# A change to a kernel

A Trainium2 kernel in Tile for eight cores. Each change is traced through the code before it is run; then its result is given, and at the end why.

## The inputs

From the reference program:

~~~python
kernel_name = 'mk_adj_resnorm_d2_adj_r2_4d058d'
~~~

The reference program's inputs, by name, type and shape, before any split over the cores:

~~~text
x: bfloat16 [3327, 256]
adj: bfloat16 [3327, 3327]
L0_gnn_Wks: bfloat16 [8, 256, 64]
L0_gnn_Wqs: bfloat16 [8, 256, 64]
L0_gnn_Wvs: bfloat16 [8, 256, 64]
L0_gnn_Wo: bfloat16 [8, 64, 256]
L1_gnn_W_sa: bfloat16 [256, 256]
L1_gnn_a_sa: bfloat16 [1, 512]
L1_gnn_W_gcnb: bfloat16 [256, 256]
L1_gnn_b_gcnb: bfloat16 [256]
L1_gnn_Wa: bfloat16 [1, 512]
L1_gnn_ba: bfloat16 [1]
L1_gnn_Wb: bfloat16 [1, 512]
L1_gnn_bb: bfloat16 [1]
~~~

## The kernel

This version passes the check below.

~~~python
import concourse.bass as bass
from concourse import mybir
F32 = mybir.dt.float32
BF = mybir.dt.bfloat16
ACTF = mybir.ActivationFunctionType
ALU = mybir.AluOpType
RG = [list(range(8))]
N = 3327
D = 256
Q = 416
NT = 26
EYE = 1.0078125
EB = 22
POOL_MASKS = (3, 7, 11, 15, 19, 23)
LO, HI = 1e-20, 1e30
FE = mybir.ALL_ENGINES
QB = [(0, 128), (128, 128), (256, 128), (384, 32)]
def input_shard_spec():
    return {}
def kernel(tc, ins, outs):
    nc = tc.nc
    x, adj, out = ins["x"], ins["adj"], outs[0]
    Wq, Wk, Wv, Wo = (ins["L0_gnn_W" + s] for s in ("qs", "ks", "vs", "o"))
    pool = tc.sbuf_pool(name="sb", bufs=1)
    psp = tc.psum_pool(name="ps", bufs=1)
    epool = tc.sbuf_pool(name="ep", bufs=1)
    with pool as sb, psp as ps, epool as ep:
        sched = tc.manual_schedule()
        sched.__enter__()
        pid = nc.sync.partition_id()
        pidv = nc.vector.partition_id()
        xq = sb.tile([128, 3, D], BF, name="xq")
        xq3 = sb.tile([32, D], BF, name="xq3")
        wq = sb.tile([128, 2, 8, 64], BF, name="wq")
        wk = sb.tile([128, 2, 8, 64], BF, name="wk")
        wv = sb.tile([128, 2, 8, 64], BF, name="wv")
        wo = sb.tile([128, 4, D + 8], BF, name="wo")
        xl = sb.tile([128, 2, D], BF, name="xl")
        arow = [(sb, ep)[k // 2].tile([104, 3328], BF, tag=("z", "u")[k // 2], bufs=2, name=f"arow{k}") for k in range(4)]
        arow3 = sb.tile([32, 3328], BF, tag="t3", name="arowl")
        blk = sb.tile([128, 3, 128], BF, name="blk")
        last = (pid * 2911 + 6) // 7 + 415
        def load_w(eng, w, src, h0, h1):
            for c in range(2):
                eng.dma_start(out=w[:, c, h0:h1], in_=src[h0:h1, c * 128:(c + 1) * 128, :].rearrange("h p k -> p h k"))
        for k in range(4):
            nc.vector.memset(arow[k][:, N:3328], 0.0)
        nc.vector.memset(arow3[:, N:3328], 0.0)
        load_w(nc.scalar, wk, Wk, 0, 2)
        load_w(nc.scalar, wv, Wv, 0, 2)
        nc.sync.dma_start(out=xq[:], in_=x[bass.ds(pid * Q, 384), :].rearrange("(b p) d -> p b d", p=128))
        nc.sync.dma_start(out=xq3[0:31, :], in_=x[bass.ds(pid * Q + 384, 31), :])
        nc.sync.dma_start(out=xq3[31:32, :], in_=x[bass.ds(last, 1), :])
        def load_adj(k):
            n = 103 if k == 3 else 104
            nc.sync.dma_start(out=arow[k][0:n, 0:N], in_=adj[bass.ds(pid * Q + 104 * k, n), :])
        load_adj(0)
        load_adj(1)
        ident = sb.tile([128, 128], BF, name="ident")
        eyec = sb.tile([128, 128], BF, name="eyec")
        ones = sb.tile([128, 128], BF, name="ones")
        identf = sb.tile([128, 128], F32, name="identf")
        epst = sb.tile([128, 1], F32, name="epst")
        s_all = sb.tile([128, 4, 13], F32, name="s_all")
        nc.gpsimd.memset(ident[:], 0.0)
        nc.gpsimd.affine_select(out=ident[:], in_=ident[:], pattern=[[-1, 128]], compare_op=ALU.not_equal, fill=1.0, base=0, channel_multiplier=1)
        load_w(nc.gpsimd, wq, Wq, 0, 2)
        for r in range(8):
            n = 31 if r == 7 else 32
            nc.gpsimd.dma_start(out=xl[(r % 4) * 32:(r % 4) * 32 + n, r // 4, :], in_=x[Q * r + 384:Q * r + 384 + n, :])
        nc.gpsimd.dma_start(out=xl[127:128, 1, :], in_=x[N - 1:N, :])
        nc.vector.memset(ones[:], 1.0)
        nc.vector.memset(epst[:], 1e-5)
        mhalf = sb.tile([128, 1], F32, name="mhalf")
        nc.vector.memset(mhalf[:], -0.5)
        warm = sb.tile([128, 1], BF, name="warm")
        nc.scalar.activation(warm[:], epst[:], ACTF.Exp)
        nc.vector.tensor_scalar_mul(eyec[:], ident[:], EYE)
        nc.vector.tensor_copy(identf[:], ident[:])
        sel = sb.tile([128, 2], F32, name="sel")
        sel4 = sb.tile([128, 1], F32, name="sel4")
        for h in range(2):
            nc.vector.tensor_tensor(out=sel[:, h:h + 1], in0=identf[:, 32 * h:32 * h + 1], in1=identf[:, 64 + 32 * h:65 + 32 * h], op=ALU.add)
        nc.vector.tensor_tensor(out=sel4[:], in0=sel[:, 0:1], in1=sel[:, 1:2], op=ALU.add)
        def spsum(dt=F32, n=512, name="s"):
            return ps.tile([128, 2, n], dt, tag="s", bufs=3, name=name)
        flip = [0]
        def bank(dt=F32, name="bk"):
            flip[0] ^= 1
            return ps.tile([128, 512 if dt == F32 else 1024], dt, tag=("o", "sm")[flip[0]], bufs=1, name=name)
        def cp(eng, dst, src):
            (eng.copy if eng is nc.scalar else eng.tensor_copy)(dst, src)
        wps = bank(name="warmps")
        for i in range(34):
            nc.tensor.matmul(wps[:, 0:128], lhsT=ones[:], rhs=ones[:], start=True, stop=True)
        xqT = sb.tile([128, 2, Q], BF, name="xqT")
        xlT = sb.tile([128, 2, D], BF, name="xlT")
        for c in range(2):
            pt = spsum(BF, 1024)
            for b in range(3):
                nc.tensor.transpose(pt[:, 0, 128 * b:128 * b + 128], xq[:, b, 128 * c:128 * c + 128], ident[:])
            nc.tensor.transpose(pt[:, 0, 384:416], xq3[:, 128 * c:128 * c + 128], ident[0:32, 0:32])
            cp((nc.vector, nc.scalar)[c], xqT[:, c, :], pt[:, 0, 0:Q])
        qTs = sb.tile([128, 4, Q], BF, name="qT")
        qT = [qTs[:, p] for p in range(4)]
        kvs = [sb.tile([128, 768], BF, name=f"kvs{p}") for p in range(4)]
        kvs0 = kvs[0]
        kv = sb.tile([128, 4, 8, 768], BF, name="kv")
        kvg = [kv[:, p] for p in range(4)]
        kl = sb.tile([128, 4, D], BF, name="kl")
        vl = sb.tile([128, 4, D], BF, name="vl")
        def proj(dst, w, p, src, n, eng):
            t = bank()
            for c in range(2):
                nc.tensor.matmul(t[:, 0:n], lhsT=w[:, c, 2 * p:2 * p + 2, :].rearrange("p h k -> p (h k)"), rhs=src[:, c, 0:n], start=(c == 0), stop=(c == 1))
            cp(eng, dst, t[:, 0:n])
        proj(kvs0[:, 0:384], wk, 0, xqT, 384, nc.vector)
        t = bank()
        for b in range(3):
            for c in range(2):
                nc.tensor.matmul(t[:, 128 * b:128 * b + 128], lhsT=xqT[:, c, 128 * b:128 * b + 128], rhs=wv[:, c, 0:2].rearrange("p h k -> p (h k)"), start=(c == 0), stop=(c == 1))
        cp(nc.scalar, kvs0[:, 384:768], t[:, 0:384])
        cc_cm = tc.collective(replica_groups=RG, shared_outs=kvg, sems=5)
        cc = cc_cm.__enter__()
        incs = []
        def bc(i, dst, src, pat="R p f -> S p R f"):
            incs.append((i, cc.remote_dma_broadcast_einops(dst, src, remote_sem=cc.sems[i], repeat=pat), dst))
        bc(0, kvg[0][:, :, 0:384], kvs0[:, 0:384])
        bc(1, kvg[0][:, :, 384:768], kvs0[:, 384:768])
        nc.vector.tensor_copy(arow[2][0:1, 0:1], kvs0[0:1, 767:768])
        load_adj(2)
        load_adj(3)
        nc.sync.dma_start(out=arow[3][103:104, 0:N], in_=adj[bass.ds(last, 1), :])
        for w, src in ((wk, Wk), (wv, Wv), (wq, Wq)):
            load_w(nc.sync, w, src, 2, 8)
        nc.sync.dma_start(out=arow3[0:31, 0:N], in_=adj[bass.ds(pid * Q + 384, 31), :])
        nc.sync.dma_start(out=arow3[31:32, 0:N], in_=adj[bass.ds(last, 1), :])
        for b in range(3):
            nc.sync.dma_start(out=blk[:, b, :], in_=adj[bass.ds(pid * Q + 128 * b, 128), bass.ds(pid * Q + 128 * b, 128)])
        nc.sync.dma_start(out=wo[:, :, 0:D], in_=Wo[:, :, :].flatten().rearrange("(c p o) -> p c o", p=128, o=D))
        wsa = sb.tile([128, 2, D], BF, name="wsa")
        wgb = sb.tile([128, 2, 258], BF, name="wgb")
        asab = sb.tile([128, 2, D], BF, name="asab")
        w8 = sb.tile([128, 2, 8], BF, name="w8")
        w4, w4l = w8[:, :, 0:4], w8[:, :, 4:8]
        brow = sb.tile([1, 258], BF, name="brow")
        nc.sync.dma_start(out=wsa[:], in_=ins["L1_gnn_W_sa"][:, :].rearrange("(c p) o -> p c o", p=128))
        nc.sync.dma_start(out=wgb[:, :, 0:256], in_=ins["L1_gnn_W_gcnb"][:, :].rearrange("(c p) o -> p c o", p=128))
        with nc.allow_non_contiguous_dma(reason="small vectors"):
            for i, w in enumerate(("Wa", "Wb")):
                v = ins["L1_gnn_" + w][0, :].rearrange("(s c p) -> p s c", p=128, c=2)
                nc.sync.dma_start(out=wgb[:, :, 256 + i], in_=v[:, 0, :])
                nc.sync.dma_start(out=w4[:, :, 2 + i], in_=v[:, 1, :])
        nc.sync.dma_start(out=asab[:].rearrange("p a b -> p (a b)"), in_=ins["L1_gnn_a_sa"][0:1, :].to_broadcast([128, 512]))
        nc.sync.dma_start(out=brow[:, 0:256], in_=ins["L1_gnn_b_gcnb"][:].rearrange("(a b) -> a b", a=1))
        nc.sync.dma_start(out=brow[:, 256:257], in_=ins["L1_gnn_ba"][:].rearrange("(a b) -> a b", a=1))
        nc.sync.dma_start(out=brow[:, 257:258], in_=ins["L1_gnn_bb"][:].rearrange("(a b) -> a b", a=1))
        blk3 = sb.tile([32, 128], BF, name="blk3")
        svT = sb.tile([128, 4, 128], BF, name="svT")
        aT = sb.tile([128, NT, Q], BF, name="aT")
        al = sb.tile([104, 4, 2, 128], BF, name="al")
        def eye(k, eng):
            own = arow[k][:, bass.ds(pidv * Q + 104 * k, 104)]
            nc.vector.tensor_tensor(out=own, in0=own, in1=eyec[0:104, 0:104], op=ALU.max)
            eng.tensor_copy(al[:, k].rearrange("p j (r c) -> p (j r) c", c=32), arow[k][:].rearrange("p (r c) -> p r c", c=Q)[:, :, 384:416])
        def transpose_adj(k, engs, gs=(0, 1, 2)):
            for g in gs:
                pt = bank(BF, "pa")
                ts = list(range(9 * g, min(9 * g + 9, NT)))
                for i, t in enumerate(ts):
                    c0 = (t // 3) * Q + (t % 3) * 128
                    src = arow[k][:, c0:c0 + 128] if t < 24 else al[:, k, t - 24, :]
                    nc.tensor.transpose(pt[:, 104 * i:104 * i + 104], src, ident[0:104, 0:104])
                cp(engs[g], aT[:, ts[0]:ts[-1] + 1, 104 * k:104 * k + 104], pt[:, 0:104 * len(ts)].rearrange("p (a b) -> p a b", b=104))
        ats = sb.tile([128, 4, Q], BF, name="at")
        at = [ats[:, p] for p in range(4)]
        def kT(p, t):
            if t < 24:
                return kvg[p][:, t // 3, (t % 3) * 128:(t % 3) * 128 + 128]
            return kl[:, p, (t - 24) * 128:(t - 24) * 128 + 128]
        def vt(p, t):
            if t < 24:
                return kvg[p][:, t // 3, 384 + (t % 3) * 128:512 + (t % 3) * 128]
            return vl[:, p, (t - 24) * 128:(t - 24) * 128 + 128]
        acc = {}
        es = {}
        def qk(p, t):
            s = spsum(name="sc")
            for h in range(2):
                r = slice(64 * h, 64 * h + 64)
                nc.tensor.matmul(s[:, h, 0:Q], lhsT=kT(p, t)[r, :], rhs=qT[p][r, :], start=True, stop=True)
            e = es[p, t] = ep.tile([128, 2, Q], BF, tag="e", bufs=EB, name="e")
            nc.scalar.activation(e[:], s[:, :, 0:Q], ACTF.Exp, scale=0.125)
        def mask(p, t):
            e = es[p, t]
            (nc.gpsimd if p * NT + t in POOL_MASKS else nc.vector).tensor_tensor(out=e[:], in0=e[:], in1=aT[:, t:t + 1, :].to_broadcast([128, 2, Q]), op=ALU.mult)
        def av(p, t):
            if t == 0:
                acc[p] = (ps.tile([128, 512], F32, tag="o", bufs=1, name="o"), ps.tile([128, 512], F32, tag="sm", bufs=1, name="sm"))
            v = vt(p, t)
            for h in range(2):
                r = slice(64 * h, 64 * h + 64)
                nc.tensor.matmul(acc[p][0][r, 0:Q], lhsT=v[:, r], rhs=es[p, t][:, h, :], start=(t == 0), stop=(t == NT - 1))
            if t == NT - 1:
                if p < 3:
                    oS = ep.tile([128, Q], F32, tag="oS", bufs=1, name="oS")
                    nc.vector.tensor_copy(oS[:], acc[p][0][:, 0:Q])
                else:
                    oS = acc[p][0]
                nrm.setdefault(p, {})["o"] = oS
        def sums(p, t):
            for h in range(2):
                g = 32 * h + 64 * (t % 2)
                nc.tensor.matmul(acc[p][1][g:g + 32, 0:Q], lhsT=ones[:, 0:32], rhs=es[p, t][:, h, :], start=(t < 2), stop=(t >= NT - 2), tile_position=(0, g))
            if t == NT - 1:
                smT = ep.tile([128, 13, 32], F32, tag="smS", bufs=1, name="smT")
                nrm.setdefault(p, {})["s"] = smT
                nc.vector.transpose(smT[:].rearrange("p a b -> p (a b)"), acc[p][1][:, 0:Q])
        nrm = {}
        def norm_s(p, other=None):
            smT = nrm[p]["s"]
            for g in range(4):
                h = 32 * (g // 2)
                nc.vector.tensor_tensor(out=s_all[32 * g:32 * g + 32, p, :], in0=smT[h:h + 32, :, 0], in1=smT[64 + h:96 + h, :, 0], op=ALU.add)
            rr = ep.tile([128, 13], F32, tag="rr", bufs=2, name="rr")
            nc.vector.reciprocal(rr[:], s_all[:, p, :])
            if other is not None:
                other()
            rp = ep.tile([128, 512], F32, tag="rp", bufs=1, name="rp")
            nrm[p]["r"] = rp
            nc.vector.transpose(rp[:, 0:Q].rearrange("p (a b) -> p a b", b=32), rr[:].unsqueeze(2).to_broadcast([128, 13, 32]))
        def norm(p):
            norm_s(p)
            nc.vector.tensor_tensor(out=at[p], in0=nrm[p]["o"][:], in1=nrm[p]["r"][:, 0:Q], op=ALU.mult)
        eye(0, nc.gpsimd)
        transpose_adj(0, (nc.scalar, nc.vector, nc.scalar))
        proj(qT[0], wq, 0, xqT, Q, nc.vector)
        eye(1, nc.gpsimd)
        transpose_adj(1, (nc.vector, nc.scalar, nc.vector))
        for i, inc, dst in incs:
            cc.wait_inc(cc.sems[i], inc, acquire=[dst])
        def xl_t():
            pt = bank(BF)
            for c in range(2):
                for j in range(2):
                    nc.tensor.transpose(pt[:, 256 * c + 128 * j:256 * c + 128 * j + 128], xl[:, j, 128 * c:128 * c + 128], ident[:])
            nc.vector.tensor_copy(xlT[:].rearrange("p a b -> p (a b)"), pt[:, 0:512])
        def mm(out, lhsT, rhs):
            for c in range(2):
                nc.tensor.matmul(out, lhsT=lhsT(c), rhs=rhs(c), start=(c == 0), stop=(c == 1))
        def w2(w, p):
            return lambda c: w[:, c, 2 * p:2 * p + 2, :].rearrange("p h k -> p (h k)")
        def kv_proj(p):
            t = spsum()
            mm(t[:, 0, 0:384], w2(wk, p), lambda c: xqT[:, c, 0:384])
            for b in range(3):
                mm(t[:, 1, 128 * b:128 * b + 128], lambda c: xqT[:, c, 128 * b:128 * b + 128], w2(wv, p))
            nc.vector.tensor_copy(kvs[p][:].rearrange("p (a b) -> p a b", b=384), t[:, :, 0:384])
        def ql_proj(p):
            t = spsum()
            if p:
                mm(t[:, 0, 0:Q], w2(wq, p), lambda c: xqT[:, c, :])
            mm(t[:, 1, 0:256], w2(wk, p), lambda c: xlT[:, c, :])
            for j in range(2):
                mm(t[:, 1, 256 + 128 * j:384 + 128 * j], lambda c: xlT[:, c, 128 * j:128 * j + 128], w2(wv, p))
            if p:
                nc.vector.tensor_copy(qT[p], t[:, 0, 0:Q])
            nc.vector.tensor_copy(kl[:, p, :], t[:, 1, 0:256])
            nc.vector.tensor_copy(vl[:, p, :], t[:, 1, 256:512])
        def eye_t(k, g):
            if g == 0:
                eye(k, nc.gpsimd)
            transpose_adj(k, (nc.vector,) * 3, (g,))
        def send(p):
            bc(p + 1, kvg[p], kvs[p][:])
            i, inc, dst = incs[-1]
            cc.wait_inc(cc.sems[i], inc, acquire=[dst])
        tiles = [(p, t) for p in range(4) for t in range(NT)]
        fill = {0: [xl_t], 2: [lambda: ql_proj(0)],
                7: [lambda: eye_t(2, 0)], 8: [lambda: eye_t(2, 1)], 9: [lambda: eye_t(2, 2)],
                10: [lambda: eye_t(3, 0), lambda: masks(3)], 11: [lambda: eye_t(3, 1), lambda: masks(6)], 12: [lambda: eye_t(3, 2), lambda: masks(9)],
                13: [lambda: masks(12)], 16: [lambda: kv_proj(1), lambda: send(1)]}
        sfill = {3: [lambda: ql_proj(1)], 4: [lambda: kv_proj(2), lambda: send(2)], 5: [lambda: ql_proj(2), lambda: small()], 6: [lambda: (lambda: norm(0))],
                 8: [lambda: kv_proj(3), lambda: send(3), lambda: cc_cm.__exit__(None, None, None)], 9: [lambda: ql_proj(3)], 11: [lambda: (lambda: norm(1))], 12: [lambda: ex.update(woT=small_w())],
                 13: [lambda: small_t(), lambda: small_x(ex["woT"])], 15: [lambda: (lambda: norm(2))]}
        srg = sb.tile([128, 8, 3], F32, name="srg")
        srd = nc.dram_tensor("srd", [256, 1], F32)
        x1d = nc.dram_tensor("x1d", [256, D], BF)
        ex = {}
        def open_x1():
            ex["x1g"] = [ep.tile([128, 8, D], BF, tag="u", bufs=2, name=f"x1g{b}") for b in range(2)] + [sb.tile([128, 8, D], BF, tag="t3", name="x1g2")]
            ex["cm"] = tc.collective(replica_groups=RG, shared_outs=[srg[:], *(g[:] for g in ex["x1g"]), srd[:, :], x1d[:, :]], sems=6)
            ex["cc"] = ex["cm"].__enter__()
        def bcx(i, dst, src, pat="R p f -> S p R f"):
            c = ex["cc"]
            inc = c.remote_dma_broadcast_einops(dst, src, remote_sem=c.sems[i], repeat=pat)
            c.wait_inc(c.sems[i], inc, acquire=[dst])
        masked = [0]
        def masks(hi):
            for i in range(masked[0], min(hi, len(tiles))):
                mask(*tiles[i])
            masked[0] = hi
        wlr = sb.tile([128, 2, 2], F32, name="wlr")
        junk = sb.tile([128, D], F32, name="junk")
        wlf = sb.tile([128, 2, 2], F32, name="wlf")
        wsum = sb.tile([128, 4], F32, name="wsum")
        wof = sb.tile([128, 4, 4], F32, name="wof")
        def small():
            a3 = arow3[:].rearrange("p (r c) -> p r c", c=Q)
            nc.vector.tensor_copy(blk3[:].rearrange("p (r c) -> p r c", c=32), a3[:, bass.ds(pidv // 4 * 4, 4), 384:416])
            g = nc.gpsimd
            for c in range(2):
                for i in range(2):
                    g.tensor_tensor(out=junk[:], in0=wsa[:, c, :], in1=asab[:, i, :], op=ALU.mult)
                    n = D
                    while n > 1:
                        n //= 2
                        o = junk[:, 0:n] if n > 1 else wlr[:, c, i:i + 1]
                        g.tensor_tensor(out=o, in0=junk[:, 0:n], in1=junk[:, n:2 * n], op=ALU.add)
            g.tensor_copy(w4[:, :, 0:2], wlr[:])
            g.memset(w4l, 0.0)
            g.tensor_tensor(out=wlf[:], in0=wlr[:], in1=w4[:, :, 0:2], op=ALU.subtract)
            g.tensor_copy(w4l[:, :, 0:2], wlf[:])
        def small_w():
            pt = spsum(BF, 1024, "pw")
            for c in range(2):
                for p in range(4):
                    nc.tensor.transpose(pt[:, 0, 512 * c + 128 * p:512 * c + 128 * p + 128], wo[:, p, 128 * c:128 * c + 128], ident[:])
            woT = ep.tile([128, 8, 128], BF, tag="rp", bufs=1, name="woT")
            nc.vector.tensor_copy(woT[:].rearrange("p a b -> p (a b)"), pt[:, 0, :])
            return woT
        def small_x(woT):
            t = spsum(name="wx")
            for p in range(5):
                k = 0
                for c in range(2):
                    for w in (w4, w4l):
                        nc.tensor.matmul(t[:, 0, 4 * p:4 * p + 4], lhsT=(woT[:, 4 * c + p, :] if p < 4 else ones[:]), rhs=w[:, c, :], start=(k == 0), stop=(k == 3))
                        k += 1
            nc.vector.tensor_copy(wof[:].rearrange("p a b -> p (a b)"), t[:, 0, 0:16])
            nc.vector.tensor_copy(wsum[:], t[:, 0, 16:20])
            nc.vector.tensor_copy(wo[:, :, D:D + 4], wof[:])
            nc.vector.tensor_tensor(out=wof[:], in0=wof[:], in1=wo[:, :, D:D + 4], op=ALU.subtract)
            nc.vector.tensor_copy(wo[:, :, D + 4:D + 8], wof[:])
        def small_t():
            pt = spsum(BF, 1024, "pa")
            for b in range(3):
                nc.tensor.transpose(pt[:, 0, 128 * b:128 * b + 128], blk[:, b, :], ident[:])
            nc.tensor.transpose(pt[:, 0, 384:416], blk3[:], ident[0:32, 0:32])
            nc.vector.tensor_copy(svT[:].rearrange("p a b -> p (a b)")[:, 0:Q], pt[:, 0, 0:Q])
        counts = [0, 0, 6, 6, 6, 8, 6, 6, 6, 4, 4, 6, 6, 6, 8, 8, 8]
        nxt = 0
        for j, n in enumerate(counts):
            group = tiles[nxt:nxt + n]
            nxt += n
            def scores(lo, hi):
                for i in range(lo, min(hi, len(tiles))):
                    qk(*tiles[i])
                    for f in fill.get(i, ()):
                        f()
            scores(6 * j, 6 * j + 3)
            for a in group:
                av(*a)
            scores(6 * j + 3, 6 * j + 5)
            later = [f() for f in sfill.get(j, ())]
            scores(6 * j + 5, 6 * j + 6)
            for a in group:
                sums(*a)
            if j >= 2:
                masks(6 * j + 6)
            for f in later:
                if callable(f):
                    f()
            if j == 14:
                open_x1()
        def yp(b):
            return (ya, yb)[b // 2][0:QB[b][1], b % 2, 0:D]
        def y_mm(y, b, first, ps_):
            q0, n = QB[b]
            y = y[0:n, b % 2, 0:D + 8]
            for p in ps_:
                nc.tensor.matmul(y, lhsT=at[p][:, q0:q0 + n], rhs=wo[:, p, :], start=(p == 0), stop=(p == 3))
                if p == 0:
                    nc.tensor.matmul(y[:, 0:D], lhsT=ident[0:n, 0:n], rhs=(xq[:, b, :] if b < 3 else xq3[:]), start=False, stop=False)
                    for c in range(2):
                        nc.tensor.matmul(y[:, D:D + 8], lhsT=xqT[:, c, q0:q0 + n], rhs=w8[:, c, :], start=False, stop=False)
        ok = sb.tile([128, 53], F32, name="ok")
        okb = sb.tile([128, 1], BF, name="okb")
        bad = sb.tile([1, 1], mybir.dt.int32, name="bad")
        sv = s_all[:].rearrange("p a b -> p (a b)")
        def check_lo(lo, hi):
            nc.vector.tensor_scalar(out=ok[:, lo:hi], in0=sv[:, lo:hi], scalar1=LO, scalar2=None, op0=ALU.is_ge)
        def check_hi(lo, hi):
            nc.vector.scalar_tensor_tensor(out=ok[:, lo:hi], in0=sv[:, lo:hi], scalar=HI, in1=ok[:, lo:hi], op0=ALU.is_le, op1=ALU.mult)
        check_lo(0, 39)
        check_hi(0, 39)
        nc.vector.tensor_reduce(out=ok[:, 52:53], in_=ok[:, 0:39], op=ALU.min, axis=mybir.AxisListType.X)
        qk(3, 24)
        qk(3, 25)
        for i in range(94, 98):
            av(*tiles[i])
        masks(len(tiles))
        for i in (98, 99):
            av(*tiles[i])
        for i in range(94, 100):
            sums(*tiles[i])
        ya = spsum(name="ya")
        y_mm(ya, 0, True, range(3))
        for i in range(100, 104):
            sums(*tiles[i])
        for i in range(100, 104):
            av(*tiles[i])
        mv = [sb.tile([128, 4, 2], F32, name=f"mv{i}") for i in range(2)]
        for m in mv:
            nc.vector.memset(m[:], 1.0)
        rs = [sb.tile([128, 4], F32, name=f"rs{i}") for i in range(2)]
        nm = [sb.tile([128, 4], F32, name="nm")]
        x1f = sb.tile([128, 4, D], F32, tag="z", bufs=2, name="x1f")
        x1b = sb.tile([128, 4, D], BF, name="x1b")
        x1l = sb.tile([128, 2, D], BF, name="x1l")
        srl = sb.tile([128, 2], F32, name="srl")
        sx = sb.tile([128, 4, 4], F32, name="sx")
        lr = ep.tile([128, 4, 128], F32, tag="rp2", bufs=1, name="lr")
        x1g = ex["x1g"]
        def ln_apply(k, d, z, b, n, eng):
            if eng is nc.scalar:
                nc.scalar.activation(d, z, ACTF.Identity, scale=rs[k][0:n, b:b + 1], bias=nm[k][0:n, b:b + 1])
            else:
                eng.tensor_scalar(out=d, in0=z, scalar1=mv[k][0:n, b, 0:1], scalar2=rs[k][0:n, b:b + 1], op0=ALU.subtract, op1=ALU.mult)
        nc.scalar.activation(warm[:], epst[:], ACTF.Sqrt)
        st = ps.tile([128, 512], F32, tag="sm", bufs=1, name="st")
        QF = (0, 128, 256, 288)
        fp = spsum(name="fp")
        yb = spsum(name="yb")
        norm_s(3, lambda: check_lo(39, 52))
        check_hi(39, 52)
        def at3(b):
            q0, n = QB[b]
            nc.vector.tensor_tensor(out=at[3][:, q0:q0 + n], in0=acc[3][0][:, q0:q0 + n], in1=nrm[3]["r"][:, q0:q0 + n], op=ALU.mult)
        def stats0(bs, other=None):
            sts = {b: ep.tile([128, 6], F32, tag="st", bufs=4, name="st") for b in bs}
            for b in bs:
                nc.vector.bn_stats(sts[b][0:QB[b][1], :], yp(b))
            if other is not None:
                other()
            for b in bs:
                n = QB[b][1]
                nc.vector.bn_aggr(mv[0][0:n, b, :], sts[b][0:n, :])
        def rstd0():
            r = rs[0][:]
            nc.scalar.activation(r, mv[0][:, :, 1], ACTF.Sqrt, bias=epst[:])
            nc.scalar.activation(warm[:], epst[:], ACTF.Exp)
            t = ep.tile([128, 4, 4], F32, tag="st2", bufs=1, name="t")
            mu = mv[0][:, :, 0].unsqueeze(1).to_broadcast([128, 4, 4])
            nc.vector.tensor_tensor(out=t[:], in0=wsum[:].unsqueeze(2).to_broadcast([128, 4, 4]), in1=mu, op=ALU.mult)
            for k, op in ((0, ALU.subtract), (4, ALU.add)):
                lo = D + k
                nc.vector.tensor_tensor(out=t[:, :, 0:2], in0=ya[:, :, lo:lo + 4].rearrange("p b i -> p i b"), in1=t[:, :, 0:2], op=op)
                nc.vector.tensor_tensor(out=t[:, :, 2], in0=yb[:, 0, lo:lo + 4], in1=t[:, :, 2], op=op)
                nc.vector.tensor_tensor(out=t[0:32, :, 3], in0=yb[0:32, 1, lo:lo + 4], in1=t[0:32, :, 3], op=op)
                if k == 0:
                    nc.vector.reciprocal(r, r)
                    nc.vector.scalar_tensor_tensor(out=nm[0][:], in0=mv[0][:, :, 0], scalar=-1.0, in1=r, op0=ALU.mult, op1=ALU.mult)
            nc.vector.tensor_tensor(out=sx[:], in0=t[:], in1=r.unsqueeze(1).to_broadcast([128, 4, 4]), op=ALU.mult)
        def fallback():
            top = sb.tile([128, 2, Q], F32, tag="t2", name="top")[:]
            fb = sb.tile([128, 2, 2, Q], F32, tag="z", bufs=2, name="fb")
            sm, mb = fb[:, 0], fb[:, 1]
            bias = ep.tile([128, 1, Q], F32, tag="e", bufs=EB, name="bias")
            e = ep.tile([128, 2, Q], BF, tag="e", bufs=EB, name="fe")
            mx = ep.tile([128, 4], F32, tag="rr", bufs=2, name="mx")
            mxr = ep.tile([128, 4, 128], F32, tag="rp", bufs=1, name="mxr")
            tp, o, den = yb, acc[3][0], st
            qc = ep.tile([128, 1, Q], BF, tag="e", bufs=EB, name="qc")
            kc = ep.tile([128, 2, 128], BF, tag="e", bufs=EB, name="kc")
            def masked_scores(p, t):
                if isinstance(t, tuple):
                    r, b = t
                    src = kv[:, bass.ds(p, 1), bass.ds(r, 1), :].rearrange("p a r (c n) -> p (a r c) n", c=2)
                    nc.scalar.copy(kc[:], src[:, :, 128 * b:128 * b + 128])
                    a = aT[:, bass.ds(r * 3 + b, 1), :]
                else:
                    for i, w in enumerate((kl, vl)):
                        nc.scalar.copy(kc[:, i:i + 1, :], w[:, bass.ds(p, 1), 128 * (t - 24):128 * (t - 24) + 128])
                    a = aT[:, t:t + 1, :]
                for h in range(2):
                    r = slice(64 * h, 64 * h + 64)
                    nc.tensor.matmul(ya[:, h, 0:Q], lhsT=kc[r, 0, :], rhs=qc[r, 0, :], start=True, stop=True)
                nc.vector.tensor_scalar(out=bias[:], in0=a, scalar1=-1.0, scalar2=10.24, op0=ALU.add, op1=ALU.mult)
                nc.vector.scalar_tensor_tensor(out=bias[:], in0=bias[:], scalar=1e30, in1=bias[:], op0=ALU.mult, op1=ALU.min)
                nc.vector.tensor_tensor(out=sm, in0=ya[:, :, 0:Q], in1=bias[:].to_broadcast([128, 2, Q]), op=ALU.add)
            def largest(p, t):
                masked_scores(p, t)
                nc.vector.tensor_tensor(out=top, in0=top, in1=sm, op=ALU.max)
            def attend(p, t, first=False, last_=False):
                masked_scores(p, t)
                nc.vector.tensor_tensor(out=sm, in0=sm, in1=mb, op=ALU.subtract)
                nc.scalar.activation(e[:], sm, ACTF.Exp, scale=0.125)
                for h in range(2):
                    r = slice(64 * h, 64 * h + 64)
                    nc.tensor.matmul(o[r, 0:Q], lhsT=kc[:, 1, r], rhs=e[:, h, :], start=first, stop=last_)
                for h in range(2):
                    r = slice(64 * h, 64 * h + 64)
                    nc.tensor.matmul(den[r, 0:Q], lhsT=ones[:, 0:64], rhs=e[:, h, :], start=first, stop=last_)
            with tc.For_i(0, 4) as p:
                nc.vector.memset(top, -3e38)
                nc.vector.tensor_copy(qc[:], qTs[:, bass.ds(p, 1), :])
                with tc.For_i(0, 8) as r:
                    for b in range(3):
                        largest(p, (r, b))
                largest(p, 24)
                largest(p, 25)
                for h in range(2):
                    for b, q0 in enumerate(QF):
                        nc.tensor.transpose(tp[:, 0, 128 * b:128 * b + 128], top[:, h, q0:q0 + 128], identf[:])
                    nc.vector.tensor_reduce(out=mx[:], in_=tp[:, 0, :].rearrange("p (a b) -> p a b", b=128), op=ALU.max, axis=mybir.AxisListType.X)
                    nc.vector.tensor_copy(mxr[:], mx[:].unsqueeze(2).to_broadcast([128, 4, 128]))
                    for b, q0 in enumerate(QF):
                        nc.tensor.transpose(tp[:, 1, q0:q0 + 128], mxr[:, b, :], identf[:])
                    nc.vector.tensor_copy(mb[:, h, :], tp[:, 1, 0:Q])
                attend(p, 24, first=True)
                with tc.For_i(0, 8) as r:
                    for b in range(3):
                        attend(p, (r, b))
                attend(p, 25, last_=True)
                nc.vector.reciprocal(top[:, 0, :], den[:, 0:Q])
                nc.vector.tensor_tensor(out=ats[:, bass.ds(p, 1), :], in0=o[:, 0:Q].unsqueeze(1), in1=top[:, 0:1, :], op=ALU.mult)
            for b in range(4):
                y_mm((ya, yb)[b // 2], b, True, range(4 if b < 2 else 3))
        at3(0)
        nc.vector.tensor_reduce(out=okb[:], in_=ok[:, 39:53], op=ALU.min, axis=mybir.AxisListType.X)
        for b in range(1, 4):
            at3(b)
        y_mm(ya, 1, True, range(3))
        y_mm(yb, 2, True, range(3))
        y_mm(yb, 3, True, range(3))
        y_mm(ya, 0, False, (3,))
        nc.tensor.matmul(fp[0:1, 0, 0:1], lhsT=okb[:], rhs=ones[:, 0:1], start=True, stop=True)
        y_mm(ya, 1, False, (3,))
        nc.vector.tensor_scalar(out=bad[:], in0=fp[0:1, 0, 0:1], scalar1=127.5, scalar2=None, op0=ALU.is_lt)
        flag = nc.values_load(bad[0:1, 0:1], engines=FE, skip_runtime_bounds_check_because="a comparison gives 0 or 1")
        stats0((0, 1))
        def keep_warm(k):
            for i in range(k):
                nc.tensor.matmul(st[:, 0:Q], lhsT=ones[:], rhs=xqT[:, 0, :], start=True, stop=True)
        with tc.If(flag != 0, preferred_fallthrough_block=False):
            fallback()
            stats0((0, 1))
        y_mm(yb, 2, False, (3,))
        y_mm(yb, 3, False, (3,))
        keep_warm(4)
        stats0((2, 3))
        rstd0()
        def apply0(b, eng):
            n = QB[b][1]
            ln_apply(0, x1b[0:n, b, :], yp(b), b, n, eng)
        keep_warm(2)
        slp = spsum(name="slp")[:, 0]
        apply0(0, nc.scalar)
        nc.vector.tensor_copy(lr[:], sx[:, 0, :].unsqueeze(2).to_broadcast([128, 4, 128]))
        apply0(1, nc.vector)
        bcx(0, srg[:], sx[:, 1, 0:3])
        bcx(2, x1g[0][:], x1b[:, 0, :])
        bcx(1, srd[:, :], sx[0:32, 1, 3:4], "R p f -> S (R p) f")
        bcx(3, x1g[1][:], x1b[:, 1, :])
        apply0(2, nc.scalar)
        apply0(3, nc.vector)
        bcx(4, x1g[2][:], x1b[:, 2, :])
        bcx(5, x1d[:, :], x1b[0:32, 3, :], "R p f -> S (R p) f")
        ex["cm"].__exit__(None, None, None)
        nc.sync.dma_start(out=srl[:], in_=srd[:, :].rearrange("(j p) f -> p (j f)", p=128))
        nc.sync.dma_start(out=x1l[:], in_=x1d[:, :].rearrange("(j p) f -> p j f", p=128))
        for b, (q0, n) in enumerate(QB):
            nc.tensor.transpose(slp[:, q0:q0 + n], lr[0:n, b, :], identf[0:n, 0:n])
        keep_warm(6)
        for b in range(3):
            nc.vector.tensor_copy(aT[:, bass.ds(pidv * 3 + b, 1), 128 * b:128 * b + 128], svT[:, b:b + 1, :])
        nc.vector.tensor_copy(aT[:, bass.ds(pidv // 4 + 24, 1), 384:416], svT[:, 3:4, 0:32])
        def x1t(t):
            return x1g[t % 3][:, t // 3, :] if t < 24 else x1l[:, t - 24, :]
        order = [3 * r + b for b in range(3) for r in range(8)] + [24, 25]
        cl = sb.tile([128, 1, Q], BF, name="cl")
        nc.scalar.activation(cl[:, 0, :], slp[:, 0:Q], ACTF.Exp, scale=-0.01)
        def x1_res(b):
            n = QB[b][1]
            ln_apply(0, x1f[0:n, b, :], yp(b), b, n, nc.scalar)
        es = {}
        ets = []
        for g in range(NT // 2):
            a, b = order[2 * g:2 * g + 2]
            et = ep.tile([128, 2, Q], BF, tag="e", bufs=EB, name="et")
            es[a], es[b] = et[:, 0, :], et[:, 1, :]
            ets.append(et)
        POOL_E = (3, 5, 6, 8, 9, 11, 12)
        e1s = [ep.tile([128, 2, Q], BF, tag="e", bufs=EB, name="e1") for k in range(5)]
        def pre(g, eng):
            a, b = order[2 * g:2 * g + 2]
            eng.tensor_tensor(out=ets[g][:], in0=aT[:, a:b + 1:b - a, :], in1=cl[:].to_broadcast([128, 2, Q]), op=ALU.mult)
        for g in POOL_E:
            pre(g, nc.gpsimd)
        for g in range(3):
            pre(g, nc.vector)
        nsr = sb.tile([128, 26], F32, name="nsr")
        dsr = sb.tile([128, 26], F32, name="dsr")
        aA = spsum(name="aA")
        for i, t in enumerate(order):
            for c in range(2):
                nc.tensor.matmul(aA[:, c, 0:Q], lhsT=x1t(t)[:, 128 * c:128 * c + 128], rhs=aT[:, t, :], start=(i == 0), stop=(i == NT - 1))
        gA = sb.tile([128, 2, Q], BF, name="gA")
        gE = sb.tile([128, 2, Q], BF, name="gE")
        sES = sb.tile([128, Q], F32, name="sES")
        rden = sb.tile([128, 4], F32, name="rden")
        gate = sb.tile([128, 2, 4], F32, name="gate")
        nc.vector.memset(gate[:], 0.0)
        t2 = sb.tile([128, 4, D], F32, tag="t2", name="t2")
        z2 = sb.tile([128, 4, D], F32, tag="z", bufs=2, name="z2")
        ob = sb.tile([128, 4, D], BF, name="ob")
        PARTS = [(0, 256), (256, 160)]
        aE = {}
        sE = {}
        fb = {}
        fa = {}
        def att(part, lo, hi, sums_):
            q0, n = PARTS[part]
            for i in range(lo, hi):
                t = order[i]
                for c in range(2):
                    nc.tensor.matmul(aE[part][:, c, 0:n], lhsT=x1t(t)[:, 128 * c:128 * c + 128], rhs=es[t][:, q0:q0 + n], start=(i == 0), stop=(i == NT - 1))
            for k in range(*sums_):
                q = 32 * (k % 4)
                nc.tensor.matmul(sE[part][q:q + 32, 0:n], lhsT=ones[:, 0:32], rhs=es[order[k]][:, q0:q0 + n], start=(k < 4), stop=(k >= NT - 4), tile_position=(0, q))
        def open_part(part):
            aE[part] = spsum(name="aE")
            sE[part] = ps.tile([128, 512], F32, tag=("o", "sm")[part], bufs=1, name="sE")
        def conv(b):
            q0, n = QB[b]
            f = fb[b // 2][0:n, b % 2, 0:D + 2]
            for c in range(2):
                nc.tensor.matmul(f, lhsT=gA[:, c, q0:q0 + n], rhs=wgb[:, c, :], start=(c == 0), stop=False)
            nc.tensor.matmul(f, lhsT=ones[0:1, 0:n], rhs=brow[:], start=False, stop=True)
        def gates(part):
            lo = 2 * part
            for b in (lo, lo + 1):
                n = QB[b][1]
                nc.vector.tensor_tensor(out=gate[0:n, :, b], in0=fb[part][0:n, b % 2, D:D + 2], in1=sx[0:n, 2:4, b], op=ALU.add)
            g = gate[:, :, lo:lo + 2]
            nc.scalar.activation(g, g, ACTF.Tanh, scale=0.5)
            nc.vector.tensor_scalar(out=g, in0=g, scalar1=0.5, scalar2=0.5, op0=ALU.mult, op1=ALU.add)
        def gated(b):
            n = QB[b][1]
            nc.scalar.activation(t2[0:n, b, :], fb[b // 2][0:n, b % 2, 0:D], ACTF.Copy, scale=gate[0:n, 1, b:b + 1])
        def prep_den(part):
            q0, n = PARTS[part]
            nc.vector.tensor_scalar_add(sES[:, q0:q0 + n], sE[part][:, 0:n], 2.5e-6)
        def prep(part):
            q0, n = PARTS[part]
            nc.scalar.copy(gE[:, 0, q0:q0 + n], aE[part][:, 0, 0:n])
            nc.scalar.copy(gE[:, 1, q0:q0 + n], aE[part][:, 1, 0:n])
        def mix(b):
            q0, n = QB[b]
            f = fa[b // 2]
            for c in range(2):
                nc.tensor.matmul(f[0:n, b % 2, 0:D], lhsT=gE[:, c, q0:q0 + n], rhs=wsa[:, c, :], start=(c == 0), stop=(c == 1))
        def den(b):
            q0, n = QB[b]
            d = sE[b // 2][0:n, 300 + b:301 + b]
            nc.tensor.matmul(d, lhsT=sES[:, q0:q0 + n], rhs=sel4[:], start=True, stop=True)
        def out_a(b):
            n = QB[b][1]
            part = b // 2
            r = rden[0:n, b:b + 1]
            nc.vector.reciprocal(r, sE[part][0:n, 300 + b:301 + b])
            nc.vector.tensor_tensor(out=r, in0=r, in1=gate[0:n, 0, b:b + 1], op=ALU.mult)
            z = z2[0:n, b, :]
            nc.vector.scalar_tensor_tensor(out=z, in0=fa[part][0:n, b % 2, 0:D], scalar=r, in1=t2[0:n, b, :], op0=ALU.mult, op1=ALU.add)
            nc.scalar.activation(z, z, ACTF.Tanh, scale=0.5)
        def out_b(b, other=None):
            n = QB[b][1]
            z = z2[0:n, b, :]
            st = ep.tile([128, 6], F32, tag="st", bufs=4, name="st")
            nc.vector.bn_stats(st[0:n, :], z)
            if other is not None:
                other()
            nc.vector.bn_aggr(mv[1][0:n, b, :], st[0:n, :])
            r = rs[1][0:n, b:b + 1]
            nc.vector.tensor_scalar_add(r, mv[1][0:n, b, 1:2], 1e-5)
            nc.gpsimd.tensor_tensor(out=r, in0=r, in1=mhalf[0:n, :], op=ALU.pow)
        def out_z(b):
            n = QB[b][1]
            z = z2[0:n, b, :]
            nc.vector.scalar_tensor_tensor(out=z, in0=z, scalar=0.5, in1=x1f[0:n, b, :], op0=ALU.mult, op1=ALU.add)
        def out_c(b):
            n = QB[b][1]
            ln_apply(1, ob[0:n, b, :], z2[0:n, b, :], b, n, nc.vector)
            send_out(b)
        og = kv[:, 1].rearrange("p r (b d) -> p r b d", b=3)
        od = nc.dram_tensor("od", [256, D], BF)
        def send_out(b):
            c = occ
            dst, src, pat = (og[:, :, b, :], ob[:, b, :], "R p f -> S p R f") if b < 3 else (od[:, :], ob[0:32, 3, :], "R p f -> S (R p) f")
            inc = c.remote_dma_broadcast_einops(dst, src, remote_sem=c.sems[b], repeat=pat)
            c.wait_inc(c.sems[b], inc, acquire=[dst])
        def store(b):
            if b < 3:
                r7 = out[7 * Q + 128 * b:7 * Q + 128 * b + 128, :]
                nc.sync.dma_start(out=out[0:7 * Q, :].rearrange("(r q) d -> r q d", q=Q)[:, 128 * b:128 * b + 128, :].rearrange("r q d -> q r d"), in_=og[:, 0:7, b, :])
                nc.sync.dma_start(out=r7, in_=og[:, 7, b, :])
            else:
                nc.scalar.dma_start(out=out[0:7 * Q, :].rearrange("(r q) d -> r q d", q=Q)[:, 384:416, :], in_=od[0:224, :].rearrange("(r q) d -> r q d", q=32))
                nc.scalar.dma_start(out=out[7 * Q + 384:N, :], in_=od[224:255, :])
        nc.scalar.activation(nsr[:, 0:24], srg[:].rearrange("p r b -> p (r b)"), ACTF.Copy, scale=-1.0)
        nc.scalar.activation(dsr[:, 0:24], srg[:].rearrange("p r b -> p (r b)"), ACTF.Exp, scale=-0.01)
        with tc.collective(replica_groups=RG, shared_outs=[og, od[:, :]], sems=4) as occ:
            for i, t in enumerate(order):
                if i == 22:
                    nc.scalar.activation(nsr[:, 24:26], srl[:], ACTF.Copy, scale=-1.0)
                    nc.scalar.activation(dsr[:, 24:26], srl[:], ACTF.Exp, scale=-0.01)
                    nc.scalar.copy(gA[:, 0, :], aA[:, 0, 0:Q])
                    nc.scalar.copy(gA[:, 1, :], aA[:, 1, 0:Q])
                e1t = e1s[i // 2 % 5]
                nc.scalar.activation(e1t[:, i % 2, :], slp[:, 0:Q], ACTF.Exp, bias=nsr[:, t:t + 1], scale=-1.0)
                nc.vector.tensor_scalar(out=es[t], in0=es[t], scalar1=dsr[:, t:t + 1], scalar2=None, op0=ALU.mult)
                if i % 2 == 1:
                    g = i // 2 + 3
                    if g < NT // 2 and g not in POOL_E:
                        pre(g, nc.vector)
                    nc.vector.tensor_tensor(out=ets[i // 2][:], in0=ets[i // 2][:], in1=e1t[:], op=ALU.min)
                if 9 <= i < 13:
                    x1_res(i - 9)
            open_part(0)
            att(0, 0, 13, (0, 12))
            att(0, 13, NT, (12, NT))
            fb[0] = spsum(name="fb")
            conv(0)
            prep_den(0)
            prep(0)
            conv(1)
            gates(0)
            gated(0)
            gated(1)
            open_part(1)
            fa[0] = spsum(name="fa")
            den(0)
            mix(0)
            den(1)
            mix(1)
            out_a(0)
            out_a(1)
            fb[1] = spsum(name="fb")
            conv(2)
            conv(3)
            gates(1)
            gated(2)
            gated(3)
            out_z(0)
            out_b(0)
            out_z(1)
            out_b(1, lambda: out_c(0))
            out_c(1)
            att(1, 0, 13, (0, 12))
            store(0)
            store(1)
            att(1, 13, 19, (12, NT))
            prep_den(1)
            att(1, 19, 25, (0, 0))
            den(2)
            den(3)
            att(1, 25, NT, (0, 0))
            prep(1)
            fa[1] = spsum(name="fa")
            mix(2)
            out_a(2)
            mix(3)
            out_a(3)
            out_z(2)
            out_b(2)
            out_z(3)
            out_b(3, lambda: out_c(2))
            out_c(3)
            store(2)
            store(3)
        sched.__exit__(None, None, None)
~~~

## The check

Each version is built for the chip and then run in the instruction-level simulator with its race detector on. The run must end, and the outputs must be finite and agree with the reference within bounds. A version can fail by a data race, a semaphore race, a deadlock, NaN or inf, wrong values, a read of memory that it has not written, or a refusal by the build. The simulator fills memory that was never written with NaN and refuses most reads of bytes that still belong to an earlier tile. Tile gives a tile its slot at its first write; tiles of one tag take their slots in the order in which the code first writes them, while other ready work may be reordered; a deadlock over slots is found when the kernel is built. The race detector takes semaphore waits and drains, with what follows from them, as order. Queue order serves between TensorE's matmuls and transposes, except in the row-tile case below; on another engine it does not order a compute instruction's write after an earlier compute instruction's read, whatever the distance. It also counts as data races, when nothing orders them, two engines on one PSUM bank and 32-partition quadrant, reads included; two matmuls from different row tiles of one tiling mode into one bank and quadrant; and two Pool instructions in which different Q7 cores both read or both write the same 16 partitions, the cores being counted from each operand's start partition. A wait on an engine's compute instruction covers its earlier compute instructions. Most reads of SBUF or PSUM bytes last written under another tensor's name are refused, padding included.

## Change 1, to the kernel above

~~~diff
--- before.py
+++ after.py
@@ -449,7 +449,9 @@
         def rstd0():
             r = rs[0][:]
             nc.scalar.activation(r, mv[0][:, :, 1], ACTF.Sqrt, bias=epst[:])
-            nc.scalar.activation(warm[:], epst[:], ACTF.Exp)
+            nc.vector.reciprocal(r, r)
+            nc.vector.scalar_tensor_tensor(out=nm[0][:], in0=mv[0][:, :, 0], scalar=-1.0, in1=r, op0=ALU.mult, op1=ALU.mult)
+        def columns():
             t = ep.tile([128, 4, 4], F32, tag="st2", bufs=1, name="t")
             mu = mv[0][:, :, 0].unsqueeze(1).to_broadcast([128, 4, 4])
             nc.vector.tensor_tensor(out=t[:], in0=wsum[:].unsqueeze(2).to_broadcast([128, 4, 4]), in1=mu, op=ALU.mult)
@@ -458,10 +460,7 @@
                 nc.vector.tensor_tensor(out=t[:, :, 0:2], in0=ya[:, :, lo:lo + 4].rearrange("p b i -> p i b"), in1=t[:, :, 0:2], op=op)
                 nc.vector.tensor_tensor(out=t[:, :, 2], in0=yb[:, 0, lo:lo + 4], in1=t[:, :, 2], op=op)
                 nc.vector.tensor_tensor(out=t[0:32, :, 3], in0=yb[0:32, 1, lo:lo + 4], in1=t[0:32, :, 3], op=op)
-                if k == 0:
-                    nc.vector.reciprocal(r, r)
-                    nc.vector.scalar_tensor_tensor(out=nm[0][:], in0=mv[0][:, :, 0], scalar=-1.0, in1=r, op0=ALU.mult, op1=ALU.mult)
-            nc.vector.tensor_tensor(out=sx[:], in0=t[:], in1=r.unsqueeze(1).to_broadcast([128, 4, 4]), op=ALU.mult)
+            nc.vector.tensor_tensor(out=sx[:], in0=t[:], in1=rs[0][:].unsqueeze(1).to_broadcast([128, 4, 4]), op=ALU.mult)
         def fallback():
             top = sb.tile([128, 2, Q], F32, tag="t2", name="top")[:]
             fb = sb.tile([128, 2, 2, Q], F32, tag="z", bufs=2, name="fb")
@@ -526,41 +525,43 @@
                 nc.vector.reciprocal(top[:, 0, :], den[:, 0:Q])
                 nc.vector.tensor_tensor(out=ats[:, bass.ds(p, 1), :], in0=o[:, 0:Q].unsqueeze(1), in1=top[:, 0:1, :], op=ALU.mult)
             for b in range(4):
-                y_mm((ya, yb)[b // 2], b, True, range(4 if b < 2 else 3))
+                y_mm((ya, yb)[b // 2], b, True, range(4))
         at3(0)
         nc.vector.tensor_reduce(out=okb[:], in_=ok[:, 39:53], op=ALU.min, axis=mybir.AxisListType.X)
         for b in range(1, 4):
             at3(b)
         y_mm(ya, 1, True, range(3))
         y_mm(yb, 2, True, range(3))
-        y_mm(yb, 3, True, range(3))
         y_mm(ya, 0, False, (3,))
         nc.tensor.matmul(fp[0:1, 0, 0:1], lhsT=okb[:], rhs=ones[:, 0:1], start=True, stop=True)
         y_mm(ya, 1, False, (3,))
-        nc.vector.tensor_scalar(out=bad[:], in0=fp[0:1, 0, 0:1], scalar1=127.5, scalar2=None, op0=ALU.is_lt)
-        flag = nc.values_load(bad[0:1, 0:1], engines=FE, skip_runtime_bounds_check_because="a comparison gives 0 or 1")
-        stats0((0, 1))
+        y_mm(yb, 3, True, range(3))
+        y_mm(yb, 2, False, (3,))
+        y_mm(yb, 3, False, (3,))
+        stats0((0, 1), lambda: nc.vector.tensor_scalar(out=bad[:], in0=fp[0:1, 0, 0:1], scalar1=127.5, scalar2=None, op0=ALU.is_lt))
+        stats0((2, 3))
+        rstd0()
         def keep_warm(k):
             for i in range(k):
-                nc.tensor.matmul(st[:, 0:Q], lhsT=ones[:], rhs=xqT[:, 0, :], start=True, stop=True)
+                nc.tensor.matmul(acc[3][0][:, 0:Q], lhsT=ones[:], rhs=xqT[:, 0, :], start=True, stop=True)
+        keep_warm(5)
+        flag = nc.values_load(bad[0:1, 0:1], engines=FE, skip_runtime_bounds_check_because="a comparison gives 0 or 1")
         with tc.If(flag != 0, preferred_fallthrough_block=False):
             fallback()
-            stats0((0, 1))
-        y_mm(yb, 2, False, (3,))
-        y_mm(yb, 3, False, (3,))
-        keep_warm(4)
-        stats0((2, 3))
-        rstd0()
+            stats0(range(4))
+            rstd0()
         def apply0(b, eng):
             n = QB[b][1]
             ln_apply(0, x1b[0:n, b, :], yp(b), b, n, eng)
+        slp = ps.tile([128, 512], F32, tag="sm", bufs=1, name="slp")
         keep_warm(2)
-        slp = spsum(name="slp")[:, 0]
         apply0(0, nc.scalar)
+        nc.scalar.activation(warm[:], epst[:], ACTF.Exp)
+        columns()
         nc.vector.tensor_copy(lr[:], sx[:, 0, :].unsqueeze(2).to_broadcast([128, 4, 128]))
         apply0(1, nc.vector)
+        bcx(2, x1g[0][:], x1b[:, 0, :])
         bcx(0, srg[:], sx[:, 1, 0:3])
-        bcx(2, x1g[0][:], x1b[:, 0, :])
         bcx(1, srd[:, :], sx[0:32, 1, 3:4], "R p f -> S (R p) f")
         bcx(3, x1g[1][:], x1b[:, 1, :])
         apply0(2, nc.scalar)
@@ -572,7 +573,7 @@
         nc.sync.dma_start(out=x1l[:], in_=x1d[:, :].rearrange("(j p) f -> p j f", p=128))
         for b, (q0, n) in enumerate(QB):
             nc.tensor.transpose(slp[:, q0:q0 + n], lr[0:n, b, :], identf[0:n, 0:n])
-        keep_warm(6)
+        keep_warm(8)
         for b in range(3):
             nc.vector.tensor_copy(aT[:, bass.ds(pidv * 3 + b, 1), 128 * b:128 * b + 128], svT[:, b:b + 1, :])
         nc.vector.tensor_copy(aT[:, bass.ds(pidv // 4 + 24, 1), 384:416], svT[:, 3:4, 0:32])
~~~

### Trace

1. Hunks in order.
- `rstd0` keeps the Sqrt, the reciprocal of `rs[0]` and `nm[0]`. The `warm` Exp leaves it.
- New `columns()` holds the `t` (tag "st2") and `sx` arithmetic.
- `fallback` closes with `range(4)` for every block.
- The PE order changes: `y_mm(yb, 3, True, …)` moves later, and the `(3,)` parts of blocks 2 and 3 come before the If.
- `bad` is written inside `stats0((0, 1), …)`. `stats0((2, 3))`, `rstd0()` and `keep_warm(5)` run before `values_load`.
- `keep_warm` writes `acc[3][0]` (tag "o") instead of `st` (tag "sm").
- The If body gains `stats0(range(4))` and `rstd0()`.
- `slp` moves from tag "s" to tag "sm", one bank.
- Exp and `columns()` follow `apply0(0, nc.scalar)`. `bcx(2)` precedes `bcx(0)`. The last `keep_warm` has 8 trips.

2. `rstd0` and `columns`. The Sqrt reads all of `mv[0][:, :, 1]`. Rows 32 to 127 of block 3 hold the 1.0 from `nc.vector.memset(m[:], 1.0)`, and bn_aggr writes the rest before the call. `reciprocal(r, r)` follows the Sqrt across engines, and `nm[0]` reads `r` on the same engine; Tile sees both dependencies by access and orders them. `columns` multiplies by `rs[0][:]`, the reciprocal finished earlier, so `sx` gets the old product. The subtract pass (k=0) and the add pass (k=4) are unchanged. `t[32:128, :, 3]` keeps only wsum·mu, which is finite.

3. Does any y group lose a start or a term? Blocks 0 to 3 lie in `ya` bank 0, `ya` bank 1, `yb` bank 0 and `yb` bank 1. Each receives p=0 with `start=True`, the residual, p=1, p=2, and later p=3 with stop. Block 2's first part is issued before its `(3,)`. Block 3's `True, range(3)` is now after `y_mm(ya, 1, False, (3,))` and before `y_mm(yb, 3, False, (3,))`. The Trainium skill limits a start's clearing to one bank and the written quadrants, so a start in `yb` bank 1 leaves the open group in `yb` bank 0 intact. All four `at3` slices are emitted before these. The sums are complete.

4. The flag. `stats0` runs bn_stats for blocks 0 and 1, then `other()` writes `bad` from `fp[0:1, 0, 0:1]`, then bn_aggr. The fp matmul needs only `okb`, written by an earlier vector reduce, so there is no cycle. `values_load` comes after `bad` in the code. Tag "st" has 4 buffers: 2 + 2 are used before the If. Inside, `stats0(range(4))` holds exactly 4 live, after the earlier ones were read by their bn_aggr. `out_b` reuses them later. No slot is missing.

5. Taken branch. `tp = yb` is scratch, and `attend` uses `o = acc[3][0]`. Blocks 2 and 3 must then be built whole: `range(4)` does it with a new p=0 start, and no `(3,)` part remains after the If to add twice. Statistics for four blocks and `rstd0` run again; the Sqrt overwrites `r` before the second reciprocal, so it is not inverted twice. Both paths leave the same things ready.

6. `keep_warm` on `acc[3][0]`: does it destroy data still wanted? Its readers are `at3(0..3)`, all emitted before `keep_warm(5)`; Tile makes the PE writes wait for those vector reads, in bank "o" only. `fallback` restarts it with `first=True`. After the If, nothing reads `acc[3][0]`. The next "o" tile is `sE[0]`, first written in `att(0, …)`, after the 8 trips, on the same PE queue with K=128 matmuls in column tiles, so no two row tiles meet. Its starts cover k<4, one per quadrant.

7. Tag "sm": `acc[3][1]`, `st`, `slp`, `sE[1]`. `st` is now written only as `den` in the fallback, and its last reader is `nc.vector.reciprocal(top[:, 0, :], den[:, 0:Q])`. Does `slp` lack a wait when the branch is not taken? The last reader of `acc[3][1]` is the smT transpose on the vector engine, and from it follow `norm_s(3)`, the checks, `okb`, and the fp matmul on PE, which is before the slp transposes on PE. That chain does not pass through the If. When the branch is taken, `st`'s accesses are tracked like those of `top`, whose tag "t2" is likewise reused later by `t2`. How the builder places a release inside the branch is not printed, but tiles such as `mxr` and `kc` also live there alone.

8. `slp` contents: four transposes write columns 0:128, 128:256, 256:384 and 384:416 on 128 partitions, fp32. All readers take `slp[:, 0:Q]`, so each byte is written under its own name. 512 fp32 is 2 KiB, one bank. The last read is at i=25, and `sE[1]` is first written in `att(1, …)` much later.

9. Tag "s", three slots: `ya`, `fp`, `yb`. With `slp` gone, `aA` takes fp's slot, free after `bad`. Then `aE[0]` and `fb[0]` need `ya` and `yb`, released by `x1_res` at i=9..12. `fa[0]` needs `aA`, copied to gA at i=22. `fb[1]` needs `aE[0]`, freed by `prep(0)`. `aE[1]` needs `fb[0]` or `fa[0]`, freed by `gates(0)`, `gated`, `out_a`. `fa[1]` takes `fb[1]`'s or `fa[0]`'s slot. Each release is by work issued earlier than its waiter, so there is no cycle.

10. PSUM neighbours. `apply0(0, nc.scalar)` reads `ya` bank 0, then `columns` reads both `ya` banks on the vector engine. The skill says reads against reads collide on a bank and quadrant; both go through the tile `ya`, where Tile serializes a same-bank pair of engines. `apply0(2, nc.scalar)` on `yb` bank 0 follows the vector reads likewise. `keep_warm` and `slp` are in other banks, "o" and "sm".

11. Exp move: `warm` is rewritten and read by nobody. Identity is used by `apply0(0)`; the skill puts the back end in charge of loading the set an activation needs. Timing only.

12. `bcx(2)` before `bcx(0)`: `x1b[:, 0, :]` is complete after `apply0(0)`. Each call has its own `sems[i]`, its own `dst` and its own `wait_inc`. All eight cores issue the same order, so even blocking waits meet. No increment can satisfy another's wait.

13. Weighing. The riskiest new access is `slp` in the bank where `st` may or may not have been written; the fp matmul's dependence on `okb` orders the last reader of `acc[3][1]` before it on either path, and when the branch is taken `st`'s accesses are tracked. The second is `keep_warm` over `acc[3][0]`, closed by the `at3` calls before it. Values are the same arithmetic on the untaken path. No fault remains on the printed lines, and the forecast is a pass; what is left open is the builder's handling of a tile used only inside the If.

Verdict before the run: it passes the check (chance of passing: 85 in 100).

### Result

The version passed the check.

## Why change 1 passed

A near version deadlocked:

~~~text
concourse.bass_interp.DeadlockException: Deadlock detected!
Tile slp_2002 (needed by I-2034, InstMatmult from kernel.py::575) is waiting for a slot of tag 'sm' of pool 'ps' (bufs=1); all of that tag's slots are held by st_1720.
If the tiles on a line above must be live at the same time, raise bufs= for their tag or give some of them another tag.
Core 0, ins I-2035, InstMatmult from kernel.py::575 deadlocked waiting for instruction I-2034, InstMatmult from kernel.py::575 to start in instruction I-2035
Core 0, ins I-2036, InstMatmult from kernel.py::575 deadlocked waiting for instruction I-2034, InstMatmult from kernel.py::575 to start in instruction I-2036
[cut]
~~~

From that version to this one:

~~~diff
--- before.py
+++ after.py
@@ -544,5 +544,5 @@
         def keep_warm(k):
             for i in range(k):
-                nc.tensor.matmul(st[:, 0:Q], lhsT=ones[:], rhs=xqT[:, 0, :], start=True, stop=True)
+                nc.tensor.matmul(acc[3][0][:, 0:Q], lhsT=ones[:], rhs=xqT[:, 0, :], start=True, stop=True)
         keep_warm(5)
         flag = nc.values_load(bad[0:1, 0:1], engines=FE, skip_runtime_bounds_check_because="a comparison gives 0 or 1")
~~~

The fragile place is tag "sm" of pool "ps", with `bufs=1`. It now holds `slp`, whose first write is the four transposes into `slp[:, q0:q0 + n]`. In code order `keep_warm(8)` follows those transposes.

In the near version `keep_warm` wrote `st`, also tag "sm". `keep_warm(5)` gave `st` the slot, and `keep_warm(8)` still had to write it after `slp`'s first transpose. So the transpose waited for a release that needed matmuls issued behind it on the same PE queue. The message names this: `slp_2002`, needed by I-2034, waits for a slot of tag 'sm' "held by st_1720". That `keep_warm(8)` is the late use is read from the code; the message does not name it.

Here `keep_warm` writes `acc[3][0][:, 0:Q]`, tag "o". `st` is then touched only as `den` in `fallback`, ending with `nc.vector.reciprocal(top[:, 0, :], den[:, 0:Q])`, ahead of `slp`. The next "o" tile, `sE[0]`, is first written in `att(0, …)`, after all the `keep_warm` calls, and the `at3` reads come before them.

The deciding rule comes from the check's text and the message: a slot goes to a tile at first write and must be released first. In the kernel before the change `slp` came from tag "s", so `st` kept "sm" harmlessly.

On a chip. No chip run of this version is shown, and a pass in the simulator leaves that open.

The trace in hindsight. The forecast was right. Step 7 decided it, with step 6: `st` is "written only as `den` in the fallback", and `keep_warm` lies in "o". The trace did not say that a `keep_warm` left on `st` would use it after `slp`'s first write, so the real slot hazard was closed without being named; step 13 gave the `fp` matmul's order instead.

One false phrase, step 4: "the fp matmul needs only `okb`". It also reads `ones[:, 0:1]`, written far earlier, so the outcome stands.

Step 7 rested on a guess about releasing a tile used only inside the If; the pass settles that the build accepts it. Whether the simulator ran the taken branch is not shown.

To carry over. When a tile is moved onto a `bufs=1` tag, list every later use of the tag's earlier tile, calls of helper functions included: where `tc.manual_schedule()` fixes the engine's order, as here, one that is written after the new tile's first write on the same engine deadlocks the build.
